# A change to a kernel

A Trainium2 kernel in raw Bass. Each change is traced through the code before it is run; then its result is given, and at the end why.

## The inputs

From the reference program:

~~~python
kernel_name = 'mk_decoder_postln_d1_seqx_r4_1db7b8'
~~~

The reference program's inputs, by name, type and shape:

~~~text
x: float32 [8, 512, 256]
ctx_1024: float32 [8, 512, 256]
L0_attn_Wq: float32 [256, 256]
L0_attn_Wkv: float32 [256, 512]
L0_attn_q_g: float32 [16]
L0_attn_q_b: float32 [16]
L0_attn_k_g: float32 [16]
L0_attn_k_b: float32 [16]
L0_attn_Wwin: float32 [256, 32]
L0_attn_bwin: float32 [32]
L0_attn_Wout: float32 [256, 256]
L0_ffn_router_w: float32 [8, 256]
L0_ffn_expert_w1: float32 [8, 1024, 256]
L0_ffn_expert_w2: float32 [8, 256, 1024]
~~~

## The kernel

This version passes the check below. Parts that the changes do not touch are left out, as marked.

~~~python
from contextlib import ExitStack
import concourse.bass as bass
from concourse import mybir
F32 = mybir.dt.float32
I32 = mybir.dt.int32
U32 = mybir.dt.uint32
BF16 = mybir.dt.bfloat16
F16 = mybir.dt.float16
ALU = mybir.AluOpType
ACT = mybir.ActivationFunctionType
AX = mybir.AxisListType
P = 128
B, L, E = 8, 512, 256
T = B * L
C = E // P
H, D = 16, 16
K = 17
R = K // 2
CHUNK = T // P
ROWS = CHUNK + 2 * R
GROUPS = 4
GROUP = CHUNK // GROUPS
PER = L // CHUNK
PARTS = ((0, 8), (8, 16), (16, 24), (24, 30), (30, 32))
LAG = 14
QKVW = 3 * E + 2 * H
EPS = 1e-5
SCALE = D ** -0.5
PENALTY = 1e4
W0 = (K + 1) // 2
WEIGHT_LOADS = 16 * (4 * C + 5 + 2)
QT = L // P
TILES = T // P
MASKED = 1e10
LOW = 10856
N_EXP, TOP, F = 8, 2, 1024
FB = F // P
EW = C * F
PIECES = CHUNK
PIECE = N_EXP * EW // PIECES
F32_BIAS, F32_MANT = 127, 23
TOP_BITS = 15
X_BITS = 11
SLOTS = TOP * T // P + N_EXP
EXP_BITS = N_EXP.bit_length() - 1
PART = TOP * T // P // 4
AT_IDENT = 0
AT_REACH = AT_IDENT + P
AT_MASK = AT_REACH + K
AT_BELOW = AT_MASK + P
AT_COUNT = AT_BELOW + P
AT_TILE = AT_COUNT + P
AT_ROW = AT_TILE + TOP * TILES
AT_SPILL = AT_ROW + 1
N_CONST = AT_SPILL + 1
# ... lines 56 to 70 left out
def steps(eng, n, body, peeled=2, start=0, unrolled=2):
    first = max(start, peeled)
    for t in range(start, first):
        body(t, t % 2, t // 2)
    if first < n:
        with eng.Fori(first // unrolled, n // unrolled) as i:
            for v in range(unrolled):
                body(unrolled * i + v, v % 2, unrolled // 2 * i + v // 2)
def quads(eng, n, body, peeled=4):
    for t in range(peeled):
        body(t, t % 4, t // 4)
    with eng.Fori(peeled // 4, n // 4) as i:
        for v in range(4):
            body(4 * i + v, v, i)
def past(t, k):
    return not isinstance(t, int) or t >= k
def group(ap, g):
    return ap[:, g * GROUP:(g + 1) * GROUP]
def row(ap, t):
    return ap[:, bass.ds(t, 1)]
def decoder_layer(nc, x, x_steps, ctx, ctx_t, Wq, Wkv, q_g, q_b, k_g, k_b, Wwin, bwin, Wout,
                  router_t, w1_t, w2_t, shape_consts, out):
    stack = ExitStack()
    with stack:
        def sb(name, shape, dt=F32):
            return stack.enter_context(nc.sbuf_tensor(name, shape, dt))
        def sem(name):
            return stack.enter_context(nc.semaphore(name))
        x1_dram = nc.dram_tensor("x1_dram", [T, E], F32, kind="Internal").ap()
# ... lines 100 to 107 left out
        def carve(region, start, *shape):
            n = 1
            for m in shape:
                n *= m
            names = " ".join("abcd"[:len(shape)])
            ap = region[:, start:start + n]
            if len(shape) > 1:
                ap = ap.rearrange(f"p ({names}) -> p {names}", **dict(zip("abcd", shape)))
            return ap
        def next_low(phase, *shape):
            start = low_used.get(phase, 0)
            n = 1
            for m in shape:
                n *= m
            low_used[phase] = start + n
            assert start + n <= LOW, (phase, start + n)
            return carve(low, start, *shape)
# ... lines 125 to 132 left out
        x2_dram = nc.dram_tensor("x2_dram", [T, E], F32, kind="Internal").ap()
# ... lines 134 to 180 left out
        sum_dram = nc.dram_tensor("sum_dram", [T + P, E], F32, kind="Internal").ap()
        sum_group = sum_dram[0:T, :].rearrange("(g l) e -> g l e", l=QT * P)
        out_group = out.rearrange("(g l) e -> g l e", l=QT * P)
        gate_dram = nc.dram_tensor("gate_dram", [TOP * T, 1], F32, kind="Internal").ap()
# ... lines 185 to 210 left out
        q_all = carve(big, 0, CHUNK, E)
# ... lines 212 to 221 left out
        newton = carve(mid, 20 * E, CHUNK, 2 * H)
        w_in = next_low("window", C, QKVW)
        x_step = next_low("window", 2, C, P)
        win = next_low("window", CHUNK, 2 * H)
        gains = next_low("window", 2, D)
        head_sum = next_low("window", 2, 2 * H)
        gate = carve(low, 0, CHUNK, R + 1, H)
        low_used["window"] = CHUNK * (R + 1) * H
        w_out = next_low("window", C, E)
        biases = next_low("window", 2, D)
        sharp = next_low("window", CHUNK, H)
        edge = next_low("window", CHUNK, H)
        stats = next_low("window", CHUNK, 6)
        mean1 = next_low("window", CHUNK)
        rstd1 = next_low("window", CHUNK)
        spread1 = next_low("window", 2, GROUP)
        score = next_low("window", 2, K * H)
        prob = next_low("window", 2, K * H)
        peak = next_low("window", 2, H)
        total = next_low("window", 2, H)
        inv_total = next_low("window", 2, H)
        w_piece = next_low("window", 2, PIECE)
        w_squares = next_low("window", 2, PIECES)
        w_sum = next_low("window", 2)
        mixed_t = next_low("window", 2, C, P)
        tanh_y = next_low("window", 2, E)
        x_res = next_low("window", 2, E)
        y_sb = next_low("window", 2, E)
        bn6 = next_low("window", 2, 6)
        psum = stack.enter_context(nc.psum_tensor("psum", [P, 8, 512], F32))
        q_psum = psum[:, 2:4, 0:E]
        raw = psum[:, 6, 0:K * H]
        last_inv = psum[:, 6, K * H:K * H + H]
        weights_loaded = sem("weights_loaded")
        fills_made = sem("fills_made")
        halo_zeroed = sem("halo_zeroed")
        x_step_loaded = [sem("x_step_loaded0"), sem("x_step_loaded1")]
        qkv_done = sem("qkv_done")
        silu_done = sem("silu_done")
        centred = sem("centred")
        squared = sem("squared")
        var_done = sem("var_done")
        halo_loaded = sem("halo_loaded")
        sig_done = sem("sig_done")
        gained = sem("gained")
        var_eps = sem("var_eps")
# ... lines 268 to 281 left out
        av_ready = sem("av_ready")
        av_used = sem("av_used")
        mixed_copied = sem("mixed_copied")
        y_done = sem("y_done")
        tanh_done = sem("tanh_done")
        x1_last = sem("x1_last")
        norm1_shift = sem("norm1_shift")
        norm1_step = sem("norm1_step")
        last_prob = sem("last_prob")
        last_av_ready = sem("last_av_ready")
        y_parts = sem("y_parts")
        x_res_loaded = [sem("x_res_loaded0"), sem("x_res_loaded1")]
        res_done = sem("res_done")
        res_kept = sem("res_kept")
        moment_step = sem("moment_step")
        mean_added = sem("mean_added")
        var_made = sem("var_made")
        rstd_ready = sem("rstd_ready")
        x1_ready = sem("x1_ready")
        x1_stored = sem("x1_stored")
        prob_made = sem("prob_made")
        head_mean_summed = sem("head_mean_summed")
        silu_y_made = sem("silu_y_made")
        res_summed = sem("res_summed")
        qk_multiplied = sem("qk_multiplied")
# ... lines 307 to 402 left out
            def load_x_step(t, u, i):
                if past(t, 2):
                    sp.wait_ge(qkv_done, t - 1)
                src = x_steps[bass.ds(t, 1)].rearrange("a (c q) p -> q (a c) p", q=P)
                sp.dma_start(x_step[:, u], src).then_inc(x_step_loaded[u], 16)
# ... lines 408 to 419 left out
            def load_x_res(t, u, i):
                if past(t, 1):
                    sp.wait_ge(w_squared, 2 * t)
                for k, w in enumerate((w1_t, w2_t)):
                    parts = w.rearrange("e r c -> (e r c)").rearrange("(n p x) -> n p x", p=P, x=PIECE)
                    sp.dma_start(w_piece[:, k, :], parts[bass.ds(t, 1)].rearrange("a p x -> p (a x)")).then_inc(w_piece_loaded, 16)
                if past(t, 2):
                    sp.wait_ge(res_kept, t - 1)
                sp.dma_start(x_res[:, u, :], x_chunk[:, bass.ds(t, 1), :].rearrange("p a e -> p (a e)")).then_inc(x_res_loaded[u], 16)
# ... lines 429 to 452 left out
            def store_x2(b, u):
                sp.wait_ge(x2_ready, QT * (b + 1))
                sp.dma_start(x2_seq[bass.ds(b, 1)].rearrange("a (t p) e -> p (a t) e", p=P),
                             x2[:, bass.ds(QT * b, QT), :]).then_inc(x2_stored[u], 16)
# ... lines 457 to 466 left out
            def load_sums(g, v):
                if g >= 4:
                    sp.wait_ge(out_ready, QT * (g - 3))
                sp.dma_start(sum3[:, v], sum_group[g].rearrange("(p t) e -> p t e", p=P)).then_inc(y_loaded[v], 16)
# ... lines 471 to 479 left out
            def project(t, u, i):
                pe.wait_ge(x_step_loaded[u], 16 * i + 16)
                if past(t, 2):
                    pe.wait_ge(silu_done, t - 1)
                for c in range(C):
                    nc.tensor.matmul(psum[:, u, :], x_step[:, u, c, :], w_in[:, c, 0:512],
                                     start=(c == 0), stop=(c == C - 1))
                for c in range(C):
                    nc.tensor.matmul(psum[:, 2 + u, 0:QKVW - 512], x_step[:, u, c, :], w_in[:, c, 512:QKVW],
                                     start=(c == 0), stop=False, skip_group_check=True)
                nc.tensor.matmul(psum[:, 2 + u, E:E + 2 * H], ones_row, b_win[:, :],
                                 start=False, stop=True, skip_group_check=True).then_inc(qkv_done, 1)
# ... lines 492 to 517 left out
            def transpose_x1(u, c):
                for t in range(QT):
                    last = nc.tensor.transpose(psum[:, 4 + c, t * P:(t + 1) * P], x1_n[:, u, t, c * P:(c + 1) * P], ident)
                last.then_inc(x1t_done, 1)
# ... lines 522 to 562 left out
            def transpose_x2(b, b_u):
                pe.wait_ge(normed2, QT * (b + 1))
                for c in range(C):
                    for t in range(QT):
                        last = nc.tensor.transpose(psum[:, 6 + c, t * P:(t + 1) * P],
                                                   x1_n[:, b_u, t, c * P:(c + 1) * P], ident)
                last.then_inc(x2t_done, 1)
            def route(b):
                pe.wait_ge(x2t_copied, b + 1)
                for t in range(QT):
                    for c in range(C):
                        last = nc.tensor.matmul(psum[:, 7, t * N_EXP:(t + 1) * N_EXP], x2_t[:, c, t * P:(t + 1) * P],
                                                router_w[:, c, :], start=(c == 0), stop=(c == C - 1))
                last.then_inc(router_done, 1)
# ... lines 577 to 602 left out
            def block_of(w, e, k, at, n):
                return w[:, bass.ds(e, 1), k, at:at + n].rearrange("p a n -> p (a n)")
            def transpose_rows(s, v, i):
                pe.wait_ge(rows_loaded[v], 16 * i + 16)
                for c in range(C):
                    last = nc.tensor.transpose(psum[:, v % 2, c * P:(c + 1) * P], rows[:, v, c * P:(c + 1) * P], ident)
                last.then_inc(rows_t_done, 1)
            def up(u, e, j):
                dst = psum[:, 2 + 2 * u + j // 4, j % 4 * P:(j % 4 + 1) * P]
                for k, (w, x) in enumerate(((w_high, rows_hi), (w_high, rows_lo), (w_low, rows_hi))):
                    for c in range(C):
                        last = nc.tensor.matmul(dst, block_of(w, e, 0, c * F + j * P, P), x[:, u, c * P:(c + 1) * P],
                                                start=(k == 0 and c == 0), stop=(k == 2 and c == C - 1))
                return last
            def down(u, e, j):
                both = w_parts[:, bass.ds(e, 1), 2:4, j * E:(j + 1) * E].rearrange("p a k n -> p (a k) n")
                high = w_parts[:, bass.ds(e, 1), 2:3, j * E:(j + 1) * E].rearrange("p a k n -> p (a k) n")
                nc.tensor.matmul(psum[:, 6 + u, :], hid_hi[:, u, j * P:(j + 1) * P], both, start=(j == 0), stop=False,
                                 skip_group_check=True)
                return nc.tensor.matmul(psum[:, 6 + u, E:2 * E], hid_lo[:, u, j * P:(j + 1) * P], high, start=False,
                                        stop=(j == FB - 1), skip_group_check=True)
# ... lines 624 to 639 left out
            def expert(word, at):
                pair, second = divmod(at, 2)
                return (word >> (EXP_BITS * (second - 2 * pair))) & (N_EXP - 1)
            def load_word(i):
                return pe.value_load(slot_word[0:1, bass.ds(i, 1)], min_val=0, max_val=N_EXP ** 8 - 1)
            def four_lots(i):
                word = load_word(2 * i + 1)
                for v in range(4):
                    s, u = 4 * i + v, v % 2
                    transpose_rows(s, v, i)
                    products(s, u, expert(word, v - 3) if past(s, 1) else None, expert(word, v - 5) if past(s, 3) else None)
# ... lines 651 to 659 left out
        def _(act):
            def square(t, u):
                act.wait_ge(centred, t + 1)
                if past(t, 2):
                    act.wait_ge(var_done, t - 1)
                nc.scalar.activation(sq_qk[:, u, :], cen_qk[:, u, :], ACT.Square).then_inc(squared, 1)
            def silu(t, u, i):
                act.wait_ge(qkv_done, t + 1)
                if past(t, 2):
                    act.wait_ge(centred, t - 1)
                nc.scalar.activation(act_qk[:, u, :], psum[:, u, :], ACT.Silu)
                nc.scalar.activation(row(v_all, t + R), psum[:, 2 + u:3 + u, 0:E], ACT.Silu)
                nc.scalar.activation(row(win, t), psum[:, 2 + u:3 + u, E:E + 2 * H], ACT.Silu).then_inc(silu_done, 1)
                if past(t, 1):
                    square(t - 1, 1 - u)
            def head_roots(g):
                act.wait_ge(var_eps, g + 1)
                nc.scalar.activation(group(head_rstd, g), group(head_var, g), ACT.Sqrt).then_inc(root_done, 1)
# ... lines 678 to 689 left out
            def mixed_out(t, u):
                act.wait_ge(av_used, 2 * t + 2)
                if past(t, 2):
                    act.wait_ge(y_done, t - 1)
                nc.scalar.activation(mixed_t[:, u], psum[:, u:u + 1, 0:C * P].rearrange("p a (c n) -> p (a c) n", n=P),
                                     ACT.Copy).then_inc(mixed_copied, 1)
                act.wait_ge(y_done, t + 1)
                if past(t, 2):
                    act.wait_ge(res_summed, t - 1)
                nc.scalar.activation(tanh_y[:, u, :], psum[:, 4 + u, 0:E], ACT.Tanh, scale=0.5).then_inc(tanh_done, 1)
                nc.scalar.activation(y_sb[:, u, :], psum[:, 4 + u, 0:E], ACT.Copy)
                act.wait_ge(tanh_done, t + 1)
                nc.scalar.activation(tanh_y[:, u, :], tanh_y[:, u, :], ACT.Copy, scale=0.5, bias=0.5).then_inc(y_parts, 1)
            def copy_queries(t, u):
                if past(t, 2):
                    act.wait_ge(qk_multiplied, t - 1)
                nc.scalar.activation(q_psum[:, u:u + 1, :], row(q_all, t), ACT.Copy).then_inc(q_beside, 1)
            def window(t, u, i, more=True):
                act.wait_ge(score_ready, t + 1)
                nc.scalar.activation(score[:, u, :], score[:, u, :], ACT.Exp, scale=SCALE).then_inc(exp_done, 1)
                if more:
                    copy_queries(t + 2, u)
                if past(t, 2):
                    mixed_out(t - 2, u)
                if past(t, 3):
                    keep(t - 3, 1 - u)
                if past(t, LAG):
                    norm1(t - LAG)
                square_weights(t, u, i)
            def square_weights(t, u, i):
                act.wait_ge(w_piece_loaded, 32 * t + 32)
                for k in range(2):
                    nc.scalar.activation(w_piece[:, k, :], w_piece[:, k, :], ACT.Square,
                                         accum_out=w_squares[:, k, bass.ds(t, 1)]).then_inc(w_squared, 1)
            def keep(t, u):
                act.wait_ge(res_done, t + 1)
                nc.scalar.activation(row(q_all, t), x_res[:, u:u + 1, :], ACT.Copy)
                nc.scalar.activation(row(stats, t), bn6[:, u:u + 1, :], ACT.Copy).then_inc(res_kept, 1)
            def norm1(t):
                if not isinstance(t, int) or t % GROUP == 0:
                    act.wait_ge(norm1_shift, t // GROUP + 1)
                nc.scalar.activation(row(q_all, t), row(q_all, t), ACT.Identity, bias=mean1[:, bass.ds(t, 1)],
                                     scale=rstd1[:, bass.ds(t, 1)]).then_inc(x1_ready, 1)
            act.wait_ge(q_ready, GROUPS)
            for t in range(2):
                copy_queries(t, t)
            steps(act, CHUNK - 2, window, LAG)
            for t in range(CHUNK - 2, CHUNK):
                window(t, t % 2, t // 2, more=False)
            for t in range(CHUNK - LAG, PARTS[2][1]):
                norm1(t)
            mixed_out(CHUNK - 2, 0)
            keep(CHUNK - 3, 1)
            mixed_out(CHUNK - 1, 1)
            keep(CHUNK - 2, 0)
            keep(CHUNK - 1, 1)
            def copy_x1t(b):
                for c in range(C):
                    act.wait_ge(x1t_done, 2 * b + c + 1)
                    if past(b, 2):
                        act.wait_ge(router_done, b - 1)
                    nc.scalar.activation(x1_t[:, c, :], psum[:, 4 + c, :], ACT.Copy).then_inc(tok_copied, 1)
            def attend(b, u, i, more=True):
                if past(b, 2):
                    high_part(b - 2, 1)
                def exp(t):
                    act.wait_ge(peak_ready, 2 * b + t // (QT // 2) + 1)
                    if t >= 2:
                        act.wait_ge(pt_done, QT * b + t - 1)
                    elif past(b, 1):
                        act.wait_ge(pt_done, QT * b + t - 1)
                    nc.scalar.activation(probs[:, t % 2, 0:(t + 1) * P], psum[:, t, 0:(t + 1) * P], ACT.Exp,
                                         bias=bias2[:, u, t:t + 1], scale=1.0 / E ** 0.5,
                                         accum_out=row_sum[:, u, t:t + 1]).then_inc(exp2_done, 1)
                def copy(t):
                    act.wait_ge(pt_done, QT * b + t + 1)
                    if t < 2 and past(b, 1):
                        act.wait_ge(router_done, b)
                    if t >= 2:
                        act.wait_ge(av_done, QT * b + t - 1)
                    elif past(b, 1):
                        act.wait_ge(av_done, QT * b + t - 1)
                    nc.scalar.activation(probs_t[:, t % 2, 0:t + 1, :], psum[:, 4 + t % 2, 0:(t + 1) * P].rearrange(
                        "p (k n) -> p k n", n=P), ACT.Copy).then_inc(pt_copied, 1)
                if past(b, 1):
                    keep_x2(b - 1, 1 - u)
# ... lines 776 to 788 left out
            def high_part(e, k):
                act.wait_ge(w_scaled, 1)
                act.wait_ge(w_loaded, 32 * e + 32)
                if k or past(e, 1):
                    act.wait_ge(w_low_made, 2 * e + k)
                nc.scalar.activation(w_high[:, bass.ds(e, 1), k, 0:EW], w_f32[:, bass.ds(e, 1), k, :],
                                     ACT.Copy, scale=w_scale[:, k:k + 1]).then_inc(w_high_made, 1)
            def keep_x2(b, u):
                act.wait_ge(normed2, QT * (b + 1))
                nc.scalar.activation(x2[:, bass.ds(QT * b, QT), :], x1_n[:, u], ACT.Copy).then_inc(x2_ready, QT)
            def x2_transposed(b):
                act.wait_ge(x2t_done, b + 1)
                nc.scalar.activation(x2_t[:, :, :], psum[:, 6:8, :], ACT.Copy).then_inc(x2t_copied, 1)
            act.wait_ge(x1_last, CHUNK - PARTS[3][0])
            copy_x1t(0)
# ... lines 804 to 813 left out
            def lot(s, v, i):
                u = v % 2
                act.wait_ge(rows_t_done, s + 1)
                nc.scalar.activation(rows_hi[:, u, :], psum[:, u, 0:E], ACT.Copy, scale=2.0 ** X_BITS).then_inc(rows_high, 1)
                if past(s, 3):
                    result_beside(s - 3, (v + 1) % 4, i if v == 3 else i - 1)
                if past(s, 1):
                    gelu(s - 1, 1 - u)
            def result_beside(s, v, i):
                u = v % 2
                act.wait_ge(down_done, s + 1)
                act.wait_ge(gate_loaded[v], 16 * i + 16)
                if past(s, 2):
                    act.wait_ge(y_copied, s - 1)
                nc.scalar.activation(y_side[:, u, :], psum[:, 6 + u, E:2 * E], ACT.Identity,
                                     scale=gate_col[:, v, :]).then_inc(y_beside, 1)
            def gelu(s, u):
                act.wait_ge(up_done, s + 1)
                if past(s, 2):
                    act.wait_ge(hid_low, s - 1)
                nc.scalar.activation(hid[:, u, :].rearrange("p (h f) -> p h f", h=2), psum[:, 2 + 2 * u:4 + 2 * u, :], ACT.Gelu,
                                     scale=up_scale).then_inc(gelu_done, 1)
# ... lines 836 to 847 left out
            def norm3(g, u, v):
                if g >= 2:
                    act.wait_ge(out_stored[u], 16 * (g // 2))
                act.wait_ge(shift3_made, g + 1)
                for t in range(QT):
                    nc.scalar.activation(out_rows[:, u, t, :], sum3[:, v, t, :], ACT.Identity, bias=mean3[:, v, t:t + 1],
                                         scale=rstd3[:, v, t:t + 1]).then_inc(out_ready, 1)
                act.wait_ge(out_ready, QT * (g + 1))
                act.dma_start(out_group[g].rearrange("(p t) e -> p t e", p=P),
                              out_rows[:, u]).then_inc(out_stored[u], 16)
# ... lines 858 to 860 left out
        def _(pool):
            def done(ins, signal, count):
                ins.then_inc(signal, 1)
                pool.wait_ge(signal, count)
            nc.gpsimd.memset(k_all[:, 0:R, :], 0.0).then_inc(halo_zeroed, 1)
            nc.gpsimd.memset(k_all[:, R + CHUNK:ROWS, :], 0.0).then_inc(halo_zeroed, 1)
            nc.gpsimd.memset(v_all[:, 0:R, :], 0.0).then_inc(halo_zeroed, 1)
            nc.gpsimd.memset(v_all[:, R + CHUNK:ROWS, :], 0.0).then_inc(halo_zeroed, 1)
            nc.gpsimd.memset(ones_pp[:, :], 1.0).then_inc(fills_made, 1)
            nc.gpsimd.memset(minus_half[:, :], -0.5).then_inc(fills_made, 1)
            pool.wait_ge(fills_made, 2)
            def gain_qk(t, u, i):
                pool.wait_ge(centred, t + 1)
                for m, dst in enumerate((row(q_all, t), row(k_all, t + R))):
                    heads = cen_qk[:, u, m * E:(m + 1) * E].rearrange("p (h d) -> p h d", d=D)
                    nc.gpsimd.tensor_tensor(dst.rearrange("p a (h d) -> p (a h) d", d=D), heads,
                                            gains[:, m:m + 1, :].to_broadcast([P, H, D]), ALU.mult).then_inc(gained, 1)
            pool.wait_ge(weights_loaded, WEIGHT_LOADS)
            def finish_queries(g):
                pool.wait_ge(gained, 2 * GROUP * (g + 1))
                pool.wait_ge(rstd_heads, g + 1)
                part = group(q_all, g).rearrange("p s (h d) -> p s h d", d=D)
                scale = group(head_rstd, g)[:, :, 0:H].unsqueeze(3)
                done(nc.gpsimd.tensor_tensor(part, part, scale.to_broadcast([P, GROUP, H, D]), ALU.mult), q_scaled, g + 1)
                part = group(q_all, g).rearrange("p s (h d) -> p (s h) d", d=D)
                nc.gpsimd.tensor_tensor(part, part, biases[:, 0:1, :].to_broadcast([P, GROUP * H, D]), ALU.add).then_inc(q_ready, 1)
            for g in range(GROUPS):
                steps(pool, (g + 1) * GROUP, gain_qk, 2, g * GROUP)
# ... lines 889 to 892 left out
            def weigh_values(t, u):
                pool.wait_ge(inv_ready, t + 1)
                done(nc.gpsimd.tensor_tensor(prob[:, u, :].rearrange("p (w h) -> p w h", h=H),
                                             score[:, u, :].rearrange("p (w h) -> p w h", h=H),
                                             inv_total[:, u, :].unsqueeze(1).to_broadcast([P, K, H]), ALU.mult), prob_made, t + 1)
                for half, (a, n) in enumerate(((0, W0), (W0, K - W0))):
                    if past(t, 1):
                        pool.wait_ge(av_used, 2 * t + half - 1)
                    values = v_all[:, bass.ds(t + a, n), :].rearrange("p w (h d) -> p (w h) d", d=D)
                    weights = prob[:, u, a * H:(a + n) * H].unsqueeze(2).to_broadcast([P, n * H, D])
                    nc.gpsimd.tensor_tensor(av_prod[half][:, :, :].rearrange("p w (h d) -> p (w h) d", d=D),
                                            values, weights, ALU.mult).then_inc(av_ready, 1)
            def silu_add_x(t, u, i):
                pool.wait_ge(y_parts, t + 1)
                done(nc.gpsimd.tensor_tensor(tanh_y[:, u, :], tanh_y[:, u, :], y_sb[:, u, :], ALU.mult), silu_y_made, t + 1)
                pool.wait_ge(x_res_loaded[u], 16 * i + 16)
                nc.gpsimd.tensor_tensor(x_res[:, u, :], x_res[:, u, :], tanh_y[:, u, :], ALU.add).then_inc(res_summed, 1)
            def window(t, u, i):
                pool.wait_ge(peak_found, t + 1)
                scores = score[:, u, :].rearrange("p (w h) -> p w h", h=H)
                nc.gpsimd.tensor_tensor(scores, scores, peak[:, u, :].unsqueeze(1).to_broadcast([P, K, H]),
                                        ALU.subtract).then_inc(score_ready, 1)
                if past(t, 1):
                    weigh_values(t - 1, 1 - u)
                if past(t, 2):
                    silu_add_x(t - 2, u, i - 1)
            def root(var, n, count):
                pool.wait_ge(var_made, count)
                nc.gpsimd.tensor_tensor(var, var, minus_half[:, 0:n], ALU.pow).then_inc(rstd_ready, 1)
            def norm_part(k):
                a, z = PARTS[k]
                pool.wait_ge(res_kept, z)
                st, mean, rstd, n = stats[:, a:z], mean1[:, a:z], rstd1[:, a:z], 8 * k
                even, between = spread1[:, 0, 0:z - a], spread1[:, 1, 0:z - a]
                nc.gpsimd.tensor_tensor(mean, st[:, :, 1], st[:, :, 4], ALU.subtract).then_inc(norm1_step, 1)
                nc.gpsimd.tensor_tensor(even, st[:, :, 2], st[:, :, 5], ALU.add).then_inc(norm1_step, 1)
                pool.wait_ge(norm1_step, n + 2)
                nc.gpsimd.tensor_tensor(between, mean, mean, ALU.mult).then_inc(norm1_step, 1)
                nc.gpsimd.tensor_scalar(even, even, 1.0 / E, EPS, ALU.mult, ALU.add).then_inc(norm1_step, 1)
                pool.wait_ge(norm1_step, n + 4)
                nc.gpsimd.tensor_tensor(mean, st[:, :, 1], st[:, :, 4], ALU.add).then_inc(norm1_step, 1)
                nc.gpsimd.tensor_scalar(between, between, 0.25, None, ALU.mult).then_inc(norm1_step, 1)
                pool.wait_ge(norm1_step, n + 6)
                nc.gpsimd.tensor_scalar(mean, mean, -0.5, None, ALU.mult)
                nc.gpsimd.tensor_tensor(rstd, even, between, ALU.add).then_inc(norm1_step, 1)
                pool.wait_ge(norm1_step, n + 7)
                nc.gpsimd.tensor_tensor(rstd, rstd, minus_half[:, 0:z - a], ALU.pow).then_inc(norm1_step, 1)
                pool.wait_ge(norm1_step, n + 8)
                nc.gpsimd.tensor_tensor(mean, mean, rstd, ALU.mult).then_inc(norm1_shift, 1)
            for k in range(3):
                steps(pool, PARTS[k][1] + 4, window, 6, PARTS[k - 1][1] + 4 if k else 0)
                norm_part(k)
            steps(pool, CHUNK, window, 6, PARTS[2][1] + 4)
            norm_part(3)
            silu_add_x(CHUNK - 2, 0, CHUNK // 2 - 1)
            silu_add_x(CHUNK - 1, 1, CHUNK // 2 - 1)
            norm_part(4)
            for b in range(B):
                root(rstd2[:, b % 2, :], QT, b + 1)
            for i in range(TOP * TILES // PART):
                pool.wait_ge(slot_hits, i + 1)
# ... lines 954 to 960 left out
            def fetch_rows(s, v):
                if s >= 4:
                    pool.wait_ge(rows_t_done, s - 3)
                nc.gpsimd.indirect_dma_start(rows[:, v, :], None, x2_dram, bass.IndirectOffsetOnAxis(slot_src[:, s:s + 1], 0)
                                             ).then_inc(rows_loaded[v], 16)
            def fetch_gates(s, v):
                if s >= 4:
                    pool.wait_ge(y_copied, s - 3)
                else:
                    pool.wait_ge(f_tables_stored, 48)
                nc.gpsimd.indirect_dma_start(gate_col[:, v, :], None, gate_dram, bass.IndirectOffsetOnAxis(slot_pair[:, s:s + 1], 0)
                                             ).then_inc(gate_loaded[v], 16)
            def send(s, v):
                pool.wait_ge(y_copied, s + 1)
                if s:
                    pool.wait_ge(y_added, 16 * s)
                nc.gpsimd.indirect_dma_start(sum_dram, bass.IndirectOffsetOnAxis(slot_dst[:, s:s + 1], 0), y_rows[:, v, :], None,
                                             compute_op=ALU.add).then_inc(y_added, 16)
# ... lines 979 to 988 left out
        def _(dve):
            def done(ins, signal, count):
                ins.then_inc(signal, 1)
                dve.wait_ge(signal, count)
            def moments(st, mean, var, count):
                done(nc.vector.tensor_tensor(mean, st[:, :, 1], st[:, :, 4], ALU.subtract), moment_step, 4 * count + 1)
                done(nc.vector.tensor_tensor(var, mean, mean, ALU.mult), moment_step, 4 * count + 2)
                nc.vector.tensor_tensor(mean, st[:, :, 1], st[:, :, 4], ALU.add).then_inc(mean_added, 1)
                done(nc.vector.tensor_scalar(var, var, 0.25, EPS, ALU.mult, ALU.add), moment_step, 4 * count + 3)
                done(nc.vector.scalar_tensor_tensor(var, st[:, :, 2], 1.0 / E, var, ALU.mult, ALU.add), moment_step, 4 * count + 4)
                dve.wait_ge(mean_added, count + 1)
                nc.vector.tensor_scalar(mean, mean, 0.5, None, ALU.mult)
                nc.vector.scalar_tensor_tensor(var, st[:, :, 5], 1.0 / E, var, ALU.mult, ALU.add).then_inc(var_made, 1)
            def variance(t, u):
                dve.wait_ge(squared, t + 1).then_inc(dve_waited, 1)
                nc.vector.tensor_reduce(row(head_var, t).rearrange("p a x -> p (a x)"),
                                        sq_qk[:, u, :].rearrange("p (x d) -> p x d", d=D),
                                        op=ALU.add, axis=AX.X).then_inc(var_done, 1)
            def centre(t, u, i):
                dve.wait_ge(silu_done, t + 1)
                heads = act_qk[:, u, :].rearrange("p (x d) -> p x d", d=D)
                done(nc.vector.tensor_reduce(head_sum[:, u, :], heads, op=ALU.add, axis=AX.X), head_mean_summed, t + 1)
                if past(t, 2):
                    dve.wait_ge(gained, 2 * t - 2)
                nc.vector.scalar_tensor_tensor(cen_qk[:, u, :].rearrange("p (x d) -> p x d", d=D),
                                               head_sum[:, u, :].unsqueeze(2).to_broadcast([P, 2 * H, D]), -1.0 / D, heads,
                                               ALU.mult, ALU.add).then_inc(centred, 1)
                if past(t, 1):
                    variance(t - 1, 1 - u)
            dve.wait_ge(weights_loaded, WEIGHT_LOADS)
            def finish_keys(g):
                dve.wait_ge(var_done, (g + 1) * GROUP)
                var, rstd, part = group(head_var, g), group(head_rstd, g), group(newton, g)
                nc.vector.tensor_scalar(var, var, 1.0 / D, EPS, ALU.mult, ALU.add).then_inc(var_eps, 1)
                dve.wait_ge(root_done, g + 1)
                done(nc.vector.reciprocal(rstd, rstd), newton_step, 4 * g + 1)
# ... lines 1025 to 1027 left out
                done(nc.vector.tensor_tensor(rstd, rstd, part, ALU.mult), rstd_heads, g + 1)
                dve.wait_ge(gained, 2 * GROUP * (g + 1))
                of_group = group(k_all[:, R:R + CHUNK, :], g)
                keys = of_group.rearrange("p s (h d) -> p s h d", d=D)
                done(nc.vector.tensor_tensor(keys, keys, rstd[:, :, H:2 * H].unsqueeze(3).to_broadcast([P, GROUP, H, D]),
                                             ALU.mult), k_scaled, g + 1)
                keys = of_group.rearrange("p s (h d) -> p (s h) d", d=D)
                nc.vector.tensor_tensor(keys, keys, biases[:, 1:2, :].to_broadcast([P, GROUP * H, D]), ALU.add).then_inc(k_ready, 1)
            for g in range(GROUPS):
                steps(dve, (g + 1) * GROUP, centre, 4, g * GROUP)
# ... lines 1038 to 1046 left out
            for half in range(2):
                part = slice(half * CHUNK // 2, (half + 1) * CHUNK // 2)
                for r in range(R + 1):
                    nc.vector.scalar_tensor_tensor(gate[:, part, r, :], sharp[:, part, :], float(r), edge[:, part, :], ALU.mult,
                                                   ALU.subtract).then_inc(gate_args, 1)
                dve.wait_ge(gate_args, (half + 1) * (R + 1)).then_inc(gate_arg, 1)
            dve.wait_ge(q_ready, GROUPS)
            dve.wait_ge(gate_done, 1)
            def window(t, u, i):
                dve.wait_ge(q_beside, t + 1)
                queries = q_psum[:, u:u + 1, :].to_broadcast([P, K, E])
                nc.vector.tensor_tensor(qk_prod[:, :].rearrange("p (w c) -> p w c", c=E), queries,
                                        k_all[:, bass.ds(t, K), :], ALU.mult).then_inc(qk_multiplied, 1)
                if past(t, 1):
                    sum_up(t - 1, 1 - u)
                dve.wait_ge(qk_multiplied, t + 1)
                nc.vector.tensor_reduce(raw, qk_prod[:, :].rearrange("p (x d) -> p x d", d=D),
                                        op=ALU.add, axis=AX.X).then_inc(qk_summed, 1)
                if past(t, 1):
                    invert(t - 1, 1 - u)
                by_offset = score[:, u, :].rearrange("p (w h) -> p w h", h=H)
                raw_by_offset = raw.rearrange("p (w h) -> p w h", h=H)
                gates = row(gate, t).rearrange("p a r h -> p (a r) h")
                dve.wait_ge(qk_summed, t + 1)
                if past(t, 2):
                    dve.wait_ge(prob_made, t - 1)
                nc.vector.scalar_tensor_tensor(by_offset[:, R:, :], gates, -PENALTY / SCALE, raw_by_offset[:, R:, :],
                                               ALU.mult, ALU.add).then_inc(penalised, 1)
                nc.vector.scalar_tensor_tensor(by_offset[:, R - 1::-1, :], gates[:, 1:, :], -PENALTY / SCALE,
                                               raw_by_offset[:, R - 1::-1, :], ALU.mult, ALU.add).then_inc(penalised, 1)
                dve.wait_ge(penalised, 2 * t + 2)
                nc.vector.tensor_reduce(peak[:, u, :], score[:, u, :].rearrange("p (w h) -> p h w", h=H), op=ALU.max,
                                        axis=AX.X).then_inc(peak_found, 1)
                if past(t, 3):
                    take_stats(t - 3, 1 - u)
            def sum_up(t, u):
                dve.wait_ge(exp_done, t + 1)
                nc.vector.tensor_reduce(total[:, u, :], score[:, u, :].rearrange("p (w h) -> p h w", h=H), op=ALU.add,
                                        axis=AX.X).then_inc(total_found, 1)
            def invert(t, u):
                dve.wait_ge(total_found, t + 1)
                nc.vector.reciprocal(inv_total[:, u, :], total[:, u, :]).then_inc(inv_ready, 1)
            def take_stats(t, u):
                dve.wait_ge(res_summed, t + 1)
                if past(t, 2):
                    dve.wait_ge(res_kept, t - 1)
                nc.vector.bn_stats(bn6[:, u, :], x_res[:, u, :]).then_inc(res_done, 1)
            dve.wait_ge(halo_loaded, 16 * 4 * B)
            for g in range(GROUPS):
                if g == GROUPS // 2:
                    dve.wait_ge(gate_done, 2)
                steps(dve, (g + 1) * GROUP, window, 8, g * GROUP, 4)
            sum_up(CHUNK - 1, 1)
            dve.wait_ge(total_found, CHUNK)
            done(nc.vector.reciprocal(last_inv, total[:, 1, :]), last_prob, 1)
            done(nc.vector.tensor_tensor(raw.rearrange("p (w h) -> p w h", h=H), score[:, 1, :].rearrange("p (w h) -> p w h", h=H),
                                         last_inv.unsqueeze(1).to_broadcast([P, K, H]), ALU.mult), last_prob, 2)
            for half, (a, n) in enumerate(((0, W0), (W0, K - W0))):
                values = v_all[:, CHUNK - 1 + a:CHUNK - 1 + a + n, :].rearrange("p w (h d) -> p (w h) d", d=D)
                weights = raw[:, a * H:(a + n) * H].unsqueeze(2).to_broadcast([P, n * H, D])
                nc.vector.tensor_tensor(av_last[half].rearrange("p w (h d) -> p (w h) d", d=D), values, weights,
                                        ALU.mult).then_inc(last_av_ready, 1)
            def norm_rows(part):
                a, z = PARTS[part]
                dve.wait_ge(norm1_shift, part + 1)
                for t in range(a, z):
                    nc.vector.tensor_scalar(q_all[:, t, :], q_all[:, t, :], rstd1[:, t:t + 1], mean1[:, t:t + 1], ALU.mult,
                                            ALU.add).then_inc(x1_last, 1)
            take_stats(CHUNK - 3, 1)
            take_stats(CHUNK - 2, 0)
            norm_rows(3)
            take_stats(CHUNK - 1, 1)
            dve.wait_ge(w_squared, 2 * CHUNK).then_inc(dve_waited, 1)
            nc.vector.tensor_reduce(w_sum[:, :], w_squares[:, :, :], op=ALU.add, axis=AX.X).then_inc(w_summed, 1)
            norm_rows(4)
            dve.wait_ge(w_total, 1)
            done(nc.vector.tensor_copy(w_sum[:, :], psum[:, 0, 0:2]), w_exps, 1)
            done(nc.vector.tensor_scalar(w_exp, w_sum[:, :].bitcast(I32), F32_MANT, None, ALU.logical_shift_right), w_exps, 2)
            done(nc.vector.tensor_scalar(w_exp, w_exp, F32_BIAS + 2, None, ALU.add), w_exps, 3)
            done(nc.vector.tensor_scalar(w_exp, w_exp, 1, None, ALU.logical_shift_right), w_exps, 4)
            hid_bits = TOP_BITS - (E.bit_length() - 1) // 2
            for col, k, sign, add in ((0, 0, -1, 2 * F32_BIAS + TOP_BITS), (1, 1, -1, 2 * F32_BIAS + TOP_BITS),
                                      (2, 0, 1, -X_BITS - TOP_BITS), (3, 0, -1, 2 * F32_BIAS + hid_bits),
                                      (4, 0, 1, -hid_bits), (5, 1, 1, -TOP_BITS)):
# ... lines 1131 to 1133 left out
            def attend(b, u, i, more=True):
                def mask(t):
                    dve.wait_ge(s_done, QT * b + t + 1)
                    diag = psum[:, t, t * P:(t + 1) * P]
                    nc.vector.tensor_tensor(diag, diag, consts[:, AT_MASK:AT_MASK + P], ALU.add).then_inc(masked, 1)
                def find_peak(t):
                    dve.wait_ge(masked, QT * b + t + 1)
                    nc.vector.tensor_reduce(top_peak[:, u, t:t + 1], psum[:, t, 0:(t + 1) * P], op=ALU.max,
                                            axis=AX.X).then_inc(peak_found2, 1)
                def scale_peaks(half):
                    part = slice(half * QT // 2, (half + 1) * QT // 2)
                    dve.wait_ge(peak_found2, QT * b + part.stop)
                    nc.vector.tensor_scalar(bias2[:, u, part], top_peak[:, u, part], -1.0 / E ** 0.5, None,
                                            ALU.mult).then_inc(peak_ready, 1)
# ... lines 1148 to 1164 left out
                for t in range(QT):
# ... lines 1166 to 1169 left out
                    dve.wait_ge(sum2_done, QT * b + t + 1)
                    nc.vector.bn_stats(stats2[:, u, t, :], x1_n[:, u, t, :]).then_inc(stats2_done, 1)
                dve.wait_ge(stats2_done, QT * (b + 1))
                moments(stats2[:, u], mean2[:, u, :], rstd2[:, u, :], b)
            def low_part(e, k):
                dve.wait_ge(w_high_made, 2 * e + k + 1)
                nc.vector.scalar_tensor_tensor(w_low[:, bass.ds(e, 1), k, 0:EW], w_f32[:, bass.ds(e, 1), k, :], w_scale[:, k:k + 1],
                                               w_high[:, bass.ds(e, 1), k, 0:EW], ALU.mult, ALU.subtract).then_inc(w_low_made, 1)
            def norm2(b, u):
                dve.wait_ge(rstd_ready, b + 1)
                for t in range(QT):
                    nc.vector.tensor_scalar(x1_n[:, u, t, :], x1_n[:, u, t, :], mean2[:, u, t:t + 1], rstd2[:, u, t:t + 1],
                                            ALU.subtract, ALU.mult).then_inc(normed2, 1)
            def choose(b, u):
                dve.wait_ge(router_done, b + 1)
# ... lines 1185 to 1222 left out
            def lots_done(ins):
                nonlocal n_lots
                n_lots += 1
                done(ins, lots_step, n_lots)
# ... lines 1227 to 1283 left out
            def slot_done(ins):
                nonlocal n_slot
                n_slot += 1
                done(ins, slot_step, n_slot)
# ... lines 1288 to 1296 left out
            def lot(s, v, i):
                u = v % 2
                dve.wait_ge(rows_high, s + 1)
                nc.vector.scalar_tensor_tensor(rows_lo[:, u, :], psum[:, u, 0:E], 2.0 ** X_BITS, rows_hi[:, u, :], ALU.mult,
                                               ALU.subtract).then_inc(rows_low, 1)
                if past(s, 3):
                    result_out(s - 3, (v + 1) % 4, i if v == 3 else i - 1)
                if past(s, 1):
                    split_hidden(s - 1, 1 - u)
            def split_hidden(s, u):
                dve.wait_ge(gelu_done, s + 1)
                if past(s, 2):
                    dve.wait_ge(down_done, s - 1)
                done(nc.vector.tensor_scalar(hid_hi[:, u, :], hid[:, u, :], hid_scale, None, ALU.mult), hid_high, s + 1)
                nc.vector.scalar_tensor_tensor(hid_lo[:, u, :], hid[:, u, :], hid_scale, hid_hi[:, u, :], ALU.mult,
                                               ALU.subtract).then_inc(hid_low, 1)
            def result_out(s, v, i):
                dve.wait_ge(down_done, s + 1)
                if past(s, 4):
                    dve.wait_ge(y_added, 16 * (s - 3))
                dve.wait_ge(gate_loaded[v], 16 * i + 16)
                dve.wait_ge(y_beside, s + 1)
                nc.vector.scalar_tensor_tensor(y_rows[:, v, :], psum[:, 6 + v % 2, 0:E], gate_col[:, v, :], y_side[:, v % 2, :],
                                               ALU.mult, ALU.add).then_inc(y_copied, 1)
# ... lines 1321 to 1326 left out
            def finish(g, u, v):
                dve.wait_ge(y_loaded[v], 16 * (g // 4) + 16)
                for t in range(QT):
                    nc.vector.bn_stats(stats3[:, u, t, :], sum3[:, v, t, :]).then_inc(stats3_done, 1)
                if g:
                    shift3(g - 1, (g - 1) % 4)
                dve.wait_ge(stats3_done, QT * (g + 1))
                if g >= 4:
                    dve.wait_ge(out_ready, QT * (g - 3))
                moments(stats3[:, u], mean3[:, v, :], rstd3[:, v, :], B + g)
            def shift3(g, v):
                dve.wait_ge(rstd_ready, B + g + 1)
                nc.vector.scalar_tensor_tensor(mean3[:, v, :], mean3[:, v, :], -1.0, rstd3[:, v, :], ALU.mult,
                                               ALU.mult).then_inc(shift3_made, 1)
# ... lines 1341 to 1343 left out
def kernel(x, ctx_1024, L0_attn_Wq, L0_attn_Wkv, L0_attn_q_g, L0_attn_q_b, L0_attn_k_g, L0_attn_k_b, L0_attn_Wwin,
# ... lines 1345 to 1365 left out
    aps = {n: nc.dram_tensor(n, a.shape, mybir.dt.from_np(a.dtype), kind="ExternalInput").ap() for n, a in arrays.items()}
    out = nc.dram_tensor("out", (T, E), F32, kind="ExternalOutput").ap()
# ... lines 1368 to 1371 left out
~~~

## The check

Each version is built for the chip and then run in the instruction-level simulator with its race detector on. The run must end, and the outputs must be finite and agree with the reference within bounds. A version can fail by a data race, a semaphore race, a deadlock, NaN or inf, wrong values, a read of memory that it has not written, or a refusal by the build. The simulator fills memory that was never written with NaN and refuses most reads of bytes that still belong to an earlier tile. The race detector takes semaphore waits and drains, with what follows from them, as order. Queue order serves between TensorE's matmuls and transposes, except in the row-tile case below; on another engine it does not order a compute instruction's write after an earlier compute instruction's read, whatever the distance. It also counts as data races, when nothing orders them, two engines on one PSUM bank and 32-partition quadrant, reads included; two matmuls from different row tiles of one tiling mode into one bank and quadrant; and two Pool instructions in which different Q7 cores both read or both write the same 16 partitions, the cores being counted from each operand's start partition. A wait on an engine's compute instruction covers its earlier compute instructions. Most reads of SBUF or PSUM bytes last written under another tensor's name are refused, padding included.

## Change 1, to the kernel above

~~~diff
--- before.py
+++ after.py
@@ -231,10 +231,11 @@
         biases = next_low("window", 2, D)
         sharp = next_low("window", CHUNK, H)
         edge = next_low("window", CHUNK, H)
-        stats = next_low("window", CHUNK, 6)
+        res_sum = next_low("window", CHUNK)
+        neg_mean = next_low("window", CHUNK)
+        res_spread = next_low("window", CHUNK)
         mean1 = next_low("window", CHUNK)
         rstd1 = next_low("window", CHUNK)
-        spread1 = next_low("window", 2, GROUP)
         score = next_low("window", 2, K * H)
         prob = next_low("window", 2, K * H)
         peak = next_low("window", 2, H)
@@ -247,11 +248,11 @@
         tanh_y = next_low("window", 2, E)
         x_res = next_low("window", 2, E)
         y_sb = next_low("window", 2, E)
-        bn6 = next_low("window", 2, 6)
         psum = stack.enter_context(nc.psum_tensor("psum", [P, 8, 512], F32))
         q_psum = psum[:, 2:4, 0:E]
         raw = psum[:, 6, 0:K * H]
         last_inv = psum[:, 6, K * H:K * H + H]
+        squares_beside = psum[:, 7, 0:E]
         weights_loaded = sem("weights_loaded")
         fills_made = sem("fills_made")
         halo_zeroed = sem("halo_zeroed")
@@ -291,7 +292,8 @@
         last_av_ready = sem("last_av_ready")
         y_parts = sem("y_parts")
         x_res_loaded = [sem("x_res_loaded0"), sem("x_res_loaded1")]
-        res_done = sem("res_done")
+        res_mean_made = sem("res_mean_made")
+        res_squared = sem("res_squared")
         res_kept = sem("res_kept")
         moment_step = sem("moment_step")
         mean_added = sem("mean_added")
@@ -713,8 +715,12 @@
                     mixed_out(t - 2, u)
                 if past(t, 3):
                     keep(t - 3, 1 - u)
+                if past(t, 4):
+                    take_mean(t - 4)
                 if past(t, LAG):
                     norm1(t - LAG)
+                if past(t, 4):
+                    take_spread(t - 4)
                 square_weights(t, u, i)
             def square_weights(t, u, i):
                 act.wait_ge(w_piece_loaded, 32 * t + 32)
@@ -722,9 +728,20 @@
                     nc.scalar.activation(w_piece[:, k, :], w_piece[:, k, :], ACT.Square,
                                          accum_out=w_squares[:, k, bass.ds(t, 1)]).then_inc(w_squared, 1)
             def keep(t, u):
-                act.wait_ge(res_done, t + 1)
-                nc.scalar.activation(row(q_all, t), x_res[:, u:u + 1, :], ACT.Copy)
-                nc.scalar.activation(row(stats, t), bn6[:, u:u + 1, :], ACT.Copy).then_inc(res_kept, 1)
+                act.wait_ge(res_summed, t + 1)
+                nc.scalar.activation(row(q_all, t), x_res[:, u:u + 1, :], ACT.Copy,
+                                     accum_out=res_sum[:, bass.ds(t, 1)]).then_inc(res_kept, 1)
+            def take_mean(t):
+                act.wait_ge(res_kept, t + 1)
+                nc.scalar.activation(neg_mean[:, bass.ds(t, 1)], res_sum[:, bass.ds(t, 1)], ACT.Copy,
+                                     scale=-1.0 / E).then_inc(res_mean_made, 1)
+            def take_spread(t):
+                act.wait_ge(res_mean_made, t + 1)
+                if past(t, 1):
+                    act.wait_ge(res_squared, t)
+                nc.scalar.activation(squares_beside, q_all[:, bass.ds(t, 1), :].rearrange("p a e -> p (a e)"), ACT.Square,
+                                     bias=neg_mean[:, bass.ds(t, 1)],
+                                     accum_out=res_spread[:, bass.ds(t, 1)]).then_inc(res_squared, 1)
             def norm1(t):
                 if not isinstance(t, int) or t % GROUP == 0:
                     act.wait_ge(norm1_shift, t // GROUP + 1)
@@ -738,11 +755,19 @@
                 window(t, t % 2, t // 2, more=False)
             for t in range(CHUNK - LAG, PARTS[2][1]):
                 norm1(t)
+            keep(CHUNK - 3, 1)
+            take_mean(CHUNK - 4)
             mixed_out(CHUNK - 2, 0)
-            keep(CHUNK - 3, 1)
+            take_spread(CHUNK - 4)
+            take_mean(CHUNK - 3)
+            keep(CHUNK - 2, 0)
+            take_spread(CHUNK - 3)
+            take_mean(CHUNK - 2)
             mixed_out(CHUNK - 1, 1)
-            keep(CHUNK - 2, 0)
+            take_spread(CHUNK - 2)
             keep(CHUNK - 1, 1)
+            take_mean(CHUNK - 1)
+            take_spread(CHUNK - 1)
             def copy_x1t(b):
                 for c in range(C):
                     act.wait_ge(x1t_done, 2 * b + c + 1)
@@ -921,24 +946,13 @@
                 nc.gpsimd.tensor_tensor(var, var, minus_half[:, 0:n], ALU.pow).then_inc(rstd_ready, 1)
             def norm_part(k):
                 a, z = PARTS[k]
-                pool.wait_ge(res_kept, z)
-                st, mean, rstd, n = stats[:, a:z], mean1[:, a:z], rstd1[:, a:z], 8 * k
-                even, between = spread1[:, 0, 0:z - a], spread1[:, 1, 0:z - a]
-                nc.gpsimd.tensor_tensor(mean, st[:, :, 1], st[:, :, 4], ALU.subtract).then_inc(norm1_step, 1)
-                nc.gpsimd.tensor_tensor(even, st[:, :, 2], st[:, :, 5], ALU.add).then_inc(norm1_step, 1)
-                pool.wait_ge(norm1_step, n + 2)
-                nc.gpsimd.tensor_tensor(between, mean, mean, ALU.mult).then_inc(norm1_step, 1)
-                nc.gpsimd.tensor_scalar(even, even, 1.0 / E, EPS, ALU.mult, ALU.add).then_inc(norm1_step, 1)
-                pool.wait_ge(norm1_step, n + 4)
-                nc.gpsimd.tensor_tensor(mean, st[:, :, 1], st[:, :, 4], ALU.add).then_inc(norm1_step, 1)
-                nc.gpsimd.tensor_scalar(between, between, 0.25, None, ALU.mult).then_inc(norm1_step, 1)
-                pool.wait_ge(norm1_step, n + 6)
-                nc.gpsimd.tensor_scalar(mean, mean, -0.5, None, ALU.mult)
-                nc.gpsimd.tensor_tensor(rstd, even, between, ALU.add).then_inc(norm1_step, 1)
-                pool.wait_ge(norm1_step, n + 7)
+                pool.wait_ge(res_squared, z)
+                rstd = rstd1[:, a:z]
+                nc.gpsimd.tensor_scalar(rstd, res_spread[:, a:z], 1.0 / E, EPS, ALU.mult, ALU.add).then_inc(norm1_step, 1)
+                pool.wait_ge(norm1_step, 2 * k + 1)
                 nc.gpsimd.tensor_tensor(rstd, rstd, minus_half[:, 0:z - a], ALU.pow).then_inc(norm1_step, 1)
-                pool.wait_ge(norm1_step, n + 8)
-                nc.gpsimd.tensor_tensor(mean, mean, rstd, ALU.mult).then_inc(norm1_shift, 1)
+                pool.wait_ge(norm1_step, 2 * k + 2)
+                nc.gpsimd.tensor_tensor(mean1[:, a:z], neg_mean[:, a:z], rstd, ALU.mult).then_inc(norm1_shift, 1)
             for k in range(3):
                 steps(pool, PARTS[k][1] + 4, window, 6, PARTS[k - 1][1] + 4 if k else 0)
                 norm_part(k)
@@ -1077,8 +1091,6 @@
                 dve.wait_ge(penalised, 2 * t + 2)
                 nc.vector.tensor_reduce(peak[:, u, :], score[:, u, :].rearrange("p (w h) -> p h w", h=H), op=ALU.max,
                                         axis=AX.X).then_inc(peak_found, 1)
-                if past(t, 3):
-                    take_stats(t - 3, 1 - u)
             def sum_up(t, u):
                 dve.wait_ge(exp_done, t + 1)
                 nc.vector.tensor_reduce(total[:, u, :], score[:, u, :].rearrange("p (w h) -> p h w", h=H), op=ALU.add,
@@ -1086,11 +1098,6 @@
             def invert(t, u):
                 dve.wait_ge(total_found, t + 1)
                 nc.vector.reciprocal(inv_total[:, u, :], total[:, u, :]).then_inc(inv_ready, 1)
-            def take_stats(t, u):
-                dve.wait_ge(res_summed, t + 1)
-                if past(t, 2):
-                    dve.wait_ge(res_kept, t - 1)
-                nc.vector.bn_stats(bn6[:, u, :], x_res[:, u, :]).then_inc(res_done, 1)
             dve.wait_ge(halo_loaded, 16 * 4 * B)
             for g in range(GROUPS):
                 if g == GROUPS // 2:
@@ -1112,10 +1119,7 @@
                 for t in range(a, z):
                     nc.vector.tensor_scalar(q_all[:, t, :], q_all[:, t, :], rstd1[:, t:t + 1], mean1[:, t:t + 1], ALU.mult,
                                             ALU.add).then_inc(x1_last, 1)
-            take_stats(CHUNK - 3, 1)
-            take_stats(CHUNK - 2, 0)
             norm_rows(3)
-            take_stats(CHUNK - 1, 1)
             dve.wait_ge(w_squared, 2 * CHUNK).then_inc(dve_waited, 1)
             nc.vector.tensor_reduce(w_sum[:, :], w_squares[:, :, :], op=ALU.add, axis=AX.X).then_inc(w_summed, 1)
             norm_rows(4)
~~~

### Trace

1. Diff, hunk by hunk.
 - Allocation: `stats`, `spread1` and `bn6` go; `res_sum`, `neg_mean` and `res_spread` come, each 32 words. `squares_beside` is `psum[:, 7, 0:E]`.
 - Semaphores: `res_done` goes; `res_mean_made` and `res_squared` come.
 - ACT `window`: `take_mean(t - 4)` after `keep`, `take_spread(t - 4)` after `norm1`.
 - ACT `keep`: waits `res_summed`, with one Copy to `q_all` and an accumulator output into `res_sum`. `take_mean` and `take_spread` are new.
 - ACT tail: `keep`, `take_mean`, `mixed_out` and `take_spread` for rows 28 to 31 are reordered.
 - Pool `norm_part`: waits `res_squared` at z; three steps, two of them counted in `norm1_step`.
 - DVE: `take_stats` leaves the window and the tail.

2. Space. 192 + 16 + 12 = 220 words are removed and 96 are added, so the "window" phase shrinks. The bank 7 view takes 256 of 512 fp32 columns.

3. Operands. The Trainium skill's ScalarE page gives ACTIVATE a scale, a bias that may be a `[128,1]` pointer, and an accumulator output. ScalarE may write fp32 into PSUM. `squares_beside` and the row of `q_all` are both `[P, E]`. Pool touches only SBUF: `res_spread`, `rstd1`, `minus_half`, `neg_mean`, `mean1`. These are legal.

4. Arithmetic. `neg_mean` = -sum/E, and `take_spread` sums (x - mean)². `norm_part` forms (spread/E + EPS)^-0.5, then `mean1` = neg_mean·rstd. `norm1` computes x·rstd + mean1, the same form as before. Values are right if the phases run.

5. Is `x_res` still protected once the DVE reader is gone? The load for row t waits `sp.wait_ge(res_kept, t - 1)`, met by `keep(t - 2)`, the last reader of that slot. `bn_stats` no longer reads it. Closed by that wait.

6. Does `take_spread` read finished data? `take_mean` waits `res_kept` at t + 1, so both the row in `q_all` and `res_sum` are complete; `take_spread` waits `res_mean_made` at t + 1. The previous write of `squares_beside` is covered by `act.wait_ge(res_squared, t)`. For t = 0 no earlier spread exists.

7. Can `norm1` overwrite a row still being squared? `norm1` waits `norm1_shift`, and Pool raises it after `pool.wait_ge(res_squared, z)`. Rows 0 to 7 need 8, so `take_spread(7)` is complete. `norm_rows` on DVE waits the same signal. The order holds.

8. Bank 7 in the window phase: the printed lines put projection in 0 to 3, `mixed_out` reads in 0, 1, 4, 5, queries in 2 and 3, and scores in 6. `transpose_x2` uses 6 and 7 behind `normed2`, much later. `mix` is left out, so nothing is claimed about it.

9. Progress, early parts. Pool runs windows 0 to 11, then `norm_part(0)` waits `res_squared` 8. ACT reaches `take_spread(7)` in window 11. That window needs `score_ready` 12, given by Pool's window 11. `mixed_out(9)` needs the products made by `weigh_values(9)` in Pool window 10, and `keep(8)` needs `res_summed` 9, given by `silu_add_x(8)` in Pool window 10. `norm1(0)` comes only at ACT window 14. No cycle.

10. Middle parts. `norm_part(1)` comes after Pool window 19 and needs 16: `take_spread(15)` in ACT window 19. `norm1(8)` is in window 22. `norm_part(2)` comes after window 27 and needs 24: `take_spread(23)` in ACT window 27. `norm1(16)` is in window 30. Both pass.

11. Last part, Pool side. `steps(pool, CHUNK, window, ...)` ends at t = 31, having run `silu_add_x(29)`, so `res_summed` reaches 30. Next is `norm_part(3)`, with PARTS[3] = (24, 30), whose first line waits `res_squared` 30. Only after it does Pool run `silu_add_x(CHUNK - 2, ...)`, which makes `res_summed` 31.

12. Last part, ACT side. Window 31 runs `take_spread(27)`: `res_squared` 28. Then:
 - `norm1(18..23)` passes, since `norm_part(2)` ran earlier.
 - `keep(29)` waits `res_summed` 30, which is met. `take_mean(28)` passes.
 - `mixed_out(30)` needs `av_used` 62; its products come from `weigh_values(30)` in Pool window 31. Its `res_summed` wait is 29. It can proceed.
 - `take_spread(28)` makes `res_squared` 29. `take_mean(29)` passes.
 - `keep(CHUNK - 2, 0)` is `keep(30)`: `act.wait_ge(res_summed, 31)`.
 - `take_spread(CHUNK - 3)` is `take_spread(29)`, which would make `res_squared` 30, and it stands after `keep(30)`.

13. Can either wait be met from elsewhere? `res_summed` is incremented only in `silu_add_x`, and row 30's call stands after `norm_part(3)` in Pool's stream. `res_squared` is incremented only in `take_spread`, and row 29's call stands after `keep(30)` in ACT's stream. The skill's PSUM page states that the ScalarE and GpSimdE queues are strict FIFO, so neither can overtake its own wait. ACT holds at `res_summed` 30 against 31; Pool holds at `res_squared` 29 against 30. This is a cycle with no exit.

14. Was this cycle in the version before? `norm_part(3)` waited `res_kept` 30 there, given by `keep(29)`, which stood before `keep(30)`. The wait moved one stage later to `res_squared`, while `take_spread(29)` was placed after `keep(30)`.

15. Other waiters: DVE stops at `norm_rows(3)` on `norm1_shift` 4. The rest of the kernel never starts.

16. Weighing: no earlier race or refusal follows from the printed lines. The cycle of steps 11 to 13 depends on no timing and is met on every schedule at the end of the window phase. The forecast is that ACT and Pool wait on each other for ever.

Verdict before the run: it deadlocks (chance of passing: 3 in 100).

### Result

The version deadlocked.

~~~text
DeadlockException: Deadlock detected!
simulate(): machine quiescent with 17 timeline(s) still parked — deadlock:
  core 0 I-187: parked on SemWait { wait: SyncWait { sync_type: semaphore, id: 133, ant_name: Some("x1_last"), wait_mode: sem_ge_imm, wait_value: Some(6), wait_reg: None }, receive_overhead_ns: 0 }
  core 0 I-6128: parked on SemWait { wait: SyncWait { sync_type: semaphore, id: 153, ant_name: Some("res_summed"), wait_mode: sem_ge_imm, wait_value: Some(31), wait_reg: None }, receive_overhead_ns: 8 }
  core 0 I-720: parked on SemWait { wait: SyncWait { sync_type: semaphore, id: 130, ant_name: Some("mixed_copied"), wait_mode: sem_ge_imm, wait_value: Some(32), wait_reg: None }, receive_overhead_ns: 12 }
  core 0 I-7487: parked on SemWait { wait: SyncWait { sync_type: semaphore, id: 142, ant_name: Some("res_squared"), wait_mode: sem_ge_imm, wait_value: Some(30), wait_reg: None }, receive_overhead_ns: 35 }
  core 0 I-9450: parked on SemWait { wait: SyncWait { sync_type: semaphore, id: 134, ant_name: Some("norm1_shift"), wait_mode: sem_ge_imm, wait_value: Some(4), wait_reg: None }, receive_overhead_ns: 7 }
[cut]
~~~

## Trying a fix

Steps 11 to 13 found it: the parked `res_summed` 31 is ACT's `keep(30)`, `res_squared` 30 is Pool's `norm_part(3)`. The cut message fits. The repair tried here raises `res_squared` to 30 before `keep(30)`, so `take_spread(29)` moves ahead; `norm_part(4)` follows both final sums and needs nothing.

~~~diff
--- before.py
+++ after.py
@@ -761,6 +761,6 @@
             take_spread(CHUNK - 4)
             take_mean(CHUNK - 3)
+            take_spread(CHUNK - 3)
             keep(CHUNK - 2, 0)
-            take_spread(CHUNK - 3)
             take_mean(CHUNK - 2)
             mixed_out(CHUNK - 1, 1)
~~~

`take_spread(29)` needs only `res_mean_made` 30 and `res_squared` 29, both raised earlier on ACT. Pool then passes `norm_part(3)` and finds `y_parts` 31 from `mixed_out(30)`, so `keep(30)`, `mixed_out(31)` and `keep(31)` follow. No count or space changes. The remaining risk is a late race that the deadlock hid, such as a left-out user of bank 7 or of the shrunken low region; the printed waits suggest none. Chance of passing: 88 in 100.

The patched version passed the check.

The pass confirms that the cycle is gone and that the check finds no race behind it, left-out lines included; the patched version was not run on a chip. The swap cures the fault: `res_squared` 30 now comes before `keep(30)` waits. It adds no wait and keeps the whole change. Calling `silu_add_x(CHUNK - 2, ...)` ahead of `norm_part(3)` on Pool would also break the cycle, by the printed lines; that was not run.

## Why change 1 failed

The rule is that a wait in a strict FIFO queue holds back every later instruction of that queue; it comes from the PSUM page of the Trainium skill, which calls both queues strict FIFO. Before the change `norm_part(3)` waited `res_kept` 30, and `keep(CHUNK - 3, 1)` stood ahead of `keep(CHUNK - 2, 0)`. A chip would hang too by the same queue order (not run).

The trace in hindsight. The forecast was right, and steps 11 to 13 decided it: the counts they say are awaited are those in the message, while the counts reached, 30 and 29, follow from the code, since the message does not print them. Step 15's `norm1_shift` 4 is there too. Step 8 left `mix` open, and no line of it is printed; the patched version keeps `squares_beside` in bank 7 and passes, so the check finds no conflict there.

To carry over. When a consumer's wait moves to a later stage of a pipeline, list the tail's unrolled calls on both engines and check that the call giving the last awaited count stands before any wait on something the consumer's engine issues only afterwards.
